# A change to a kernel

A Trainium2 kernel in raw Bass. Each change is traced through the code before it is run; then its result is given, and at the end why.

## The inputs

The reference program's inputs, by name, type and shape:

~~~text
x: float32 [128, 128, 64]
adj: float32 [128, 128, 128]
nodemask: float32 [128, 128]
L0_gnn_W1: float32 [128, 192]
L0_gnn_b1: float32 [192]
L0_gnn_W2: float32 [192, 64]
L0_gnn_b2: float32 [64]
L1_gnn_W0: float32 [64, 128]
L1_gnn_b0: float32 [128]
L1_gnn_W1: float32 [128, 128]
L1_gnn_b1: float32 [128]
L1_gnn_W2: float32 [128, 128]
L1_gnn_b2: float32 [128]
L1_gnn_Wout: float32 [128, 64]
L1_gnn_bout: float32 [64]
L2_gnn_weight: float32 [64, 64]
L2_gnn_bias: float32 [64]
L2_gnn_gamma: float32 [64]
L2_gnn_beta: float32 [64]
L3_gnn_t: float32 []
L3_gnn_W1: float32 [128, 64]
L3_gnn_b1: float32 [64]
L3_gnn_W2: float32 [64, 64]
L3_gnn_b2: float32 [64]
L3_gnn_E1: float32 [128, 64]
L3_gnn_be1: float32 [64]
L3_gnn_E2: float32 [64, 1]
L3_gnn_be2: float32 [1]
~~~

## The kernel

This version passes the check below. Parts that the changes do not touch are left out, as marked.

~~~python
import concourse.bass as bass
from concourse import mybir
from contextlib import ExitStack
F32 = mybir.dt.float32
F16 = mybir.dt.float16
I32 = mybir.dt.int32
ALU = mybir.AluOpType
ACT = mybir.ActivationFunctionType
AX = mybir.AxisListType
def gnn_stack_kernel(nc, a, out):
    B, N, F = a["x"].shape
    H = a["L0_gnn_W2"].shape[0]
    D1 = a["L1_gnn_W0"].shape[1]
    GS = 4
    NG = B // GS
    NI = NG // 2
    SU = 4
    SC = 2 * SU
    SS = 3
    SB = 2
    SW = 256
    MAXR = -(-N // SC)
# ... lines 23 to 29 stand in the diff
    NXC = B * F // XC
    GX = XC // F
    ctx = ExitStack()
    with ctx:
        def sb(name, shape, dt=F32):
            return ctx.enter_context(nc.sbuf_tensor(name, shape, dt))
        def sem(name):
            return ctx.enter_context(nc.semaphore(name))
        x = sb("x_all", [N, B * F])
        adjT = sb("adjT_all", [N, B * N])
        ident = sb("ident", [N, N])
        ident16 = sb("ident16", [N, N], F16)
        rankw = sb("rankw", [N, N], F16)
        ones16 = sb("ones16", [N, N], F16)
        ones = sb("ones", [N, N])
        key_i = sb("key_i", [N, MAXC + 1], I32)
        slot_key = sb("slot_key", [N, MAXC + 1])
        before16 = sb("before16", [N, N], F16)
        row_i = sb("row_i", [N, N], I32)
        row16 = sb("row16", [N, N], F16)
        row_slots = sb("row_slots", [N, N], F16)
        cand_i = sb("cand_i", [N, NC], I32)
        cand = sb("cand", [N, NC])
# ... lines 53 to 89 left out
        rstd = sb("rstd", [N, B])
        nmr = sb("nmr", [N, B])
        adj_in = sb("adj_in", [N, 2, GS * N])
        sgn = sb("sgn", [N, GS * N], F16)
        mask = sb("mask", [N, 2, GS * N], F16)
        CH = SC * N
        work = sb("work", [N, 2 * (B * F + 4 * XC)], F16)
        y = work[:, 0:2 * B * F].bitcast(F32)
        tmp = work[:, 2 * B * F:].bitcast(F32).rearrange("p (a c) -> p a c", c=XC)
        places = [0]
        def place(size):
            places[0] += size
            assert places[0] <= 2 * (B * F + 4 * XC)
            return work[:, places[0] - size:places[0]]
        onehot = place(2 * CH)
        onehot2 = place(SS * N)
        rs = place(2 * GS * CH).rearrange("p (u q t j) -> p u q t j", u=2, q=GS, t=SC)
        rs2 = place(2 * GS * SS * N).rearrange("p (u q t j) -> p u q t j", u=2, q=GS, t=SS)
        hostT = place(4 * GS * N).bitcast(F32).rearrange("p (u j) -> p u j", u=2)
        rankT = place(GS * N)
# ... lines 110 to 127 stand in the diff
        end = sb("end", [N, GS])
        shift = sb("shift", [N, GS])
        chunks = sb("chunks", [1, B], I32)
        neg_pad = sb("neg_pad", [N, 2, GS])
        h0 = sb("h0", [N, GS * F])
        hT0 = sb("hT0", [F + 1, 2, GS * N])
        ac32 = sb("ac32", [N, 4, 2 * H])
        ac_hi = sb("ac_hi", [N, 4, 2 * H], F16)
        ac_lo = sb("ac_lo", [N, 4, 2 * H], F16)
        acc = sb("acc", [N, 4, SU * H])
        hm2 = sb("hm2", [N, 2, 2 * N])
        hmTa = sb("hmTa", [N, 2, N])
        hmTb = sb("hmTb", [H - N + 1, 2, GS * N])
        SLOT = (1, 2, 4, 5)
        hn = onediff[:, 0:4 * 7 * F].bitcast(F32).rearrange("p (u f) -> p u f", u=2)
        msg = adj_in
        hid = acc[:, 0:2, 0:GS * N]
        upd = acc[:, 2:4, 0:GS * F]
        ss = sb("ss", [N, B])
        stat = acc[:, 2, GS * F:GS * F + 6 * F].rearrange("p (k f) -> p k f", f=F)
        slots = ctx.enter_context(nc.psum_tensor("slot_banks", [N, 4 * 512], F32))
        bank = [slots[:, n * 512:(n + 1) * 512] for n in range(4)]
        bank += [ctx.enter_context(nc.psum_tensor(f"bank{n}", [N, 512], F32)) for n in range(4, 8)]
# ... lines 151 to 175 left out
        def spread(ap, n):
            return ap.unsqueeze(0).broadcast_to([N, n])
# ... lines 178 to 209 left out
        def layernorm_scales(dve, n):
            v = nc.vector
            m0, q0, m1, q1 = (bn6[:, :, k] for k in (1, 2, 4, 5))
            v.tensor_tensor(msum[:, :], m0, m1, ALU.add)
            v.tensor_tensor(dif[:, :], m0, m1, ALU.subtract)
            v.tensor_tensor(var[:, :], q0, q1, ALU.add).then_inc(s_lnstep, 1)
            dve.wait_ge(s_lnstep, 2 * n - 1)
            v.scalar_tensor_tensor(out=dif[:, :], in0=dif[:, :], scalar=F / 4.0, in1=dif[:, :],
                                   op0=ALU.mult, op1=ALU.mult).then_inc(s_lnstep, 1)
            dve.wait_ge(s_lnstep, 2 * n)
            v.tensor_tensor(var[:, :], var[:, :], dif[:, :], ALU.add).then_inc(s_var64, 1)
# ... lines 221 to 223 left out
            v.scalar_tensor_tensor(out=nmr[:, :], in0=msum[:, :], scalar=-0.5, in1=rstd[:, :],
                                   op0=ALU.mult, op1=ALU.mult).then_inc(s_ln, 1)
        def stats(b):
            return nc.vector.bn_stats(bn6[:, ds(b, 1), :].rearrange("p a t -> p (a t)"), x[:, ds(b * F, F)])
        with nc.Block() as block:
# ... lines 229 to 237 left out
            def _(pool):
# ... lines 239 to 249 left out
                g.affine_select(out=rankw[:, :], in_=rankw[:, :], compare_op=ALU.is_ge, fill=0.0,
# ... lines 251 to 259 left out
                g.iota(cand_i[:, :], pattern=[[1, NC]], base=MINC, channel_multiplier=0)
                g.iota(key_i[:, :], pattern=[[SC, MAXC + 1]], base=int(KEY), channel_multiplier=0)\
# ... lines 262 to 279 left out
            def _(dve):
# ... lines 281 to 304 left out
                settled(v.tensor_tensor(wac[0:F, 0:H], w1a[:, :], w1b[:, :], ALU.add))
                v.tensor_copy(wac[0:F, H:2 * H], w1b[:, :])
                settled(v.tensor_scalar(wac[:, 0:H], wac[:, 0:H], -1.0, None, ALU.mult))
                v.tensor_reduce(wmax[0:F + 1, :], wac[:, :], AX.X, ALU.max, apply_absolute_value=True)\
                 .then_inc(s_wmax, 1)
                x_stats(2)
                dve.wait_ge(s_nmT, 1)
                v.tensor_copy(nm[:, :], bank[0][:, 0:B]).then_inc(s_nm, 1)
                dve.wait_ge(s_cnt, 1)
                settled(v.tensor_reduce(cnt_col[:, :], bank[1][:, 0:B], AX.X, ALU.add))
                v.reciprocal(rcnt[:, :], cnt_col[:, :])
                dve.wait_ge(s_wall, 1)
                settled(v.tensor_scalar(wmax_all[:, :], wmax_all[:, :], 2.0 ** -60, None, ALU.max))
                settled(v.tensor_scalar(wexp[:, :].bitcast(I32), wmax_all[:, :].bitcast(I32), 0x7F800000, None,
                                        ALU.bitwise_and))
                v.tensor_scalar(unscale[:, :], wexp[:, :], -(2.0 ** -8), None, ALU.mult)
                settled(v.reciprocal(wscale[:, :], wexp[:, :]))
                settled(v.tensor_scalar(wscale[:, :], wscale[:, :], 2.0 ** 8, None, ALU.mult))
                settled(v.tensor_scalar(wac[:, :], wac[:, :], wscale[0:F + 1, :], None, ALU.mult))
                dve.wait_ge(s_const, 1)
# ... lines 325 to 331 stand in the diff
        s_adjTp = sem("adj_transposed")
        s_sg = sem("sign_made")
        s_mask = sem("mask_made")
        s_rank = sem("ranks_made")
        s_rs = sem("ranks_copied")
        s_deg = sem("degree_row_copied")
        s_dc = sem("degree_columns_made")
# ... lines 339 to 344 stand in the diff
        s_host = sem("host_rows_ready")
        s_rkT = sem("transposed_ranks_made")
        s_rankT = sem("transposed_ranks_copied")
        s_hr = sem("host_ranks_made")
        s_hostT = sem("host_ranks_copied")
        s_rs2 = sem("host_slot_ranks_made")
        s_h = sem("h_normalised")
        s_hTp = sem("h_transposed")
        s_hT = sem("h_transpose_copied")
        s_AC = sem("AC_product_made")
        s_hi = sem("AC_high_part_made")
        s_lo = sem("AC_low_part_made")
        s_acc0 = sem("sum_initialised")
        s_G = sem("onehot_chunk_made")
        s_D = sem("onehot_difference_made")
        s_G2 = sem("shared_onehot_made")
        s_seed = sem("second_half_seeded")
        s_done = [sem(f"own_half{k}_gathered") for k in range(2)]
        s_free = [sem(f"own_half{k}_summed") for k in range(2)]
        s_done2 = sem("shared_slots_gathered")
# ... lines 365 to 372 left out
        pT, pU, pSmall = bank[6][:, 0:2 * N], bank[7][:, 0:F], bank[7][:, F:F + GS * NC]
# ... lines 374 to 376 left out
        def known(v):
            return isinstance(v, int)
# ... lines 379 to 383 left out
            last.then_inc(s_adjTp, 1)
        def pe_h(pe, g):
            for q in range(GS):
                last = nc.tensor.transpose(pH[0:F, q * N:(q + 1) * N], h0[:, q * F:(q + 1) * F], ident[:, :])
            last.then_inc(s_hTp, 1)
        def pe_rank(pe, g, p):
            pe.wait_ge(s_mask, g + 1)
            if known(g) and g == 0:
                pe.wait_ge(s_hT, 1)
            nc.tensor.matmul(pA3[:, :], rankw[:, :], mask[:, p, :], start=True, stop=True)
            nc.tensor.matmul(pDeg[:, :], ones16[:, :], mask[:, p, :], start=True, stop=True).then_inc(s_rank, 1)
        def pe_degrees(pe, g, p):
            pe.wait_ge(s_mask, g + 1)
            pe.wait_ge(s_host, g)
            for q in range(GS):
                last = nc.tensor.matmul(pSmall[:, q:q + 1], mask[:, p, q * N:(q + 1) * N], ones16[:, 0:1],
                                        start=True, stop=True)
            last.then_inc(s_dc, 1)
        def pe_sum_rows(pe, g):
            pe.wait_ge(s_rows, g + 1)
# ... lines 404 to 410 stand in the diff
            for q in range(GS):
                last = nc.tensor.matmul(pA3[:, q * N:(q + 1) * N], mask[:, p, q * N:(q + 1) * N], rankw[:, :],
                                        start=True, stop=True)
            last.then_inc(s_rkT, 1)
        def pe_host_ranks(pe, g, p):
            pe.wait_ge(s_rankT, g + 1)
            pe.wait_ge(s_host, g + 1)
            pe.wait_ge(s_deg, g + 1)
            nc.tensor.matmul(pA3[:, :].rearrange("p (q j) -> p q j", q=GS), ones16[:, :],
                             row_slots[:, :].unsqueeze(1).broadcast_to([N, GS, N]), start=True, stop=False)
            for q in range(GS):
                cols = slice(q * N, (q + 1) * N)
                nc.tensor.matmul(pA3[:, cols], rankT[:, cols], host[:, p, cols], start=False, stop=(q == GS - 1))
            for q in range(GS):
                cols = slice(q * N, (q + 1) * N)
                last = nc.tensor.matmul(pH[:, cols], host[:, p, cols], ident16[:, :], start=True, stop=True)
            last.then_inc(s_hr, 1)
        def pe_ac(pe, b, g, p, q):
            pe.wait_ge(s_hT, g + 1)
            pe.wait_ge(s_hi, b)
            if not (known(b) and b < 4):
                pe.wait_ge(s_hmT, b - 3)
            nc.tensor.matmul(pAC[:, 0:2 * H], hT0[:, p, q * N:(q + 1) * N], wac[:, :], start=True, stop=True)\
              .then_inc(s_AC, 1)
        def pe_transpose_sum(pe, b, g, p, q):
            pe.wait_ge(s_hm, b + 1)
            pe.wait_ge(s_hostT, g + 1)
            if not (known(b) and b + 4 > B):
                pe.wait_ge(s_hi, b + 4)
            else:
                pe.wait_ge(s_hmT, b)
            part = hostT[:, p, q * N:(q + 1) * N]
            pair = acc[:, q, 0:2 * H].rearrange("p (t h) -> p t h", t=2)
            for t in range(2):
                nc.tensor.matmul(pT[:, 0:N], pair[:, t, 0:N], ident[:, :], start=(t == 0), stop=False, is_transpose=True)
            nc.tensor.matmul(pT[:, 0:N], hm2[:, q % 2, 0:N], part, start=False, stop=True)
            for t in range(2):
                nc.tensor.matmul(pT[:, N:2 * N], acc[:, q, t * H + N:t * H + 2 * N], ident[:, :], start=(t == 0),
                                 stop=False, is_transpose=True)
            nc.tensor.matmul(pT[:, N:2 * N], hm2[:, q % 2, N:2 * N], part, start=False, stop=True).then_inc(s_T, 1)
        def pe_update(pe, b, g, p, q):
            pe.wait_ge(s_hmT, b + 1)
            pe.wait_ge(s_deg, g + 1)
            pe.wait_ge(s_x0, b)
            if known(b) and b == 0:
                pe.wait_ge(s_n, 2)
            nc.tensor.matmul(pU, hmTa[:, q % 2, :], w2a[:, :], start=True, stop=False)
            nc.tensor.matmul(pU, hmTb[:, p, q * N:(q + 1) * N], w2b[:, :], start=False, stop=True).then_inc(s_W2, 1)
        def pe_seeds(pair, count, node, q):
            for t in range(0, count, SB):
                for e, part in enumerate((ac_hi, ac_lo)):
                    n = SB if e == 0 else min(SB, count - t)
                    nc.tensor.matmul(unit(pair, t, n), node, part[:, q, 0:H].unsqueeze(1).broadcast_to([N, n, H]),
                                     start=(e == 0), stop=False)
        def pe_gathers(pair, count, hot, q, seeded=True):
            for t in range(count):
                for e, part in enumerate((ac_hi, ac_lo)):
                    last = nc.tensor.matmul(unit(pair, t, 1), hot(t), part[:, q, H:2 * H].unsqueeze(1),
                                            start=False, stop=(e == 1 and (t % SB == SB - 1 or t == count - 1)),
                                            skip_group_check=not seeded)
            return last
        def pe_half(pe, k, q, at, cnt, seed):
            pair = (q + k) % 2
            if seed:
                pe_seeds(pair, SU, ident16[:, :], q)
            if k == 0:
                pe.wait_ge(s_G, cnt)
            pe_gathers(pair, SU, lambda t: onehot[:, ds(at + (k * SU + t) * N, N)], q, seeded=seed)\
# ... lines 479 to 482 left out
        def pe_slots(pe, b, g, u, q, regs, first_done, halfway, between):
            cnt, prev, pos, later = regs
# ... lines 485 to 490 left out
            pe.wait_ge(s_n, g + 1)
            n = pe.value_load(chunks[0:1, ds(b, 1)], min_val=1, max_val=NC + 1)
            at = next_chunk()
            if not (known(b) and b == 0):
# ... lines 495 to 497 left out
            if not (known(b) and b == 0):
                pe.wait_ge(s_seed, b)
            pe_half(pe, 1, q, at, cnt, known(b) and b == 0)
            halfway()
# ... lines 502 to 510 left out
            pe.wait_ge(s_host, g + 1)
            pe.wait_ge(s_free[0], cnt)
            pe_seeds(q % 2, SS, host[:, u, q * N:(q + 1) * N], q)
            pe.wait_ge(s_G2, b + 1)
            pe_gathers(q % 2, SS, lambda t: onehot2[:, t * N:(t + 1) * N], q).then_inc(s_done2, 1)
        def around(i, body, *more):
            for u in range(2):
                g = 2 * i + u
                for q in range(GS):
                    nxt = None if known(g) and g == NG - 1 else g + 1
# ... lines 521 to 547 left out
        def act_rank(act, g, p, first, count):
            act.wait_ge(s_rank, g + 1)
            for t in range(first, first + count):
                last = nc.scalar.activation(rs[:, p, :, t, :], pA3[:, :].rearrange("p (q j) -> p q j", q=GS),
                                            ACT.Copy, bias=-float(t))
            if first + count == SC:
# ... lines 554 to 565 left out
        def act_host_slots(act, g, p):
            act.wait_ge(s_hostT, g + 1)
            for t in range(SS):
                last = nc.scalar.activation(rs2[:, p, :, t, :], ranks2.rearrange("p (q j) -> p q j", q=GS),
                                            ACT.Copy, bias=-float(t))
            last.then_inc(s_rs2, 1)
        def act_degrees(act, g, p, updates):
            act.wait_ge(s_rank, g + 1)
            if updates is not None:
                act.wait_ge(s_W2, updates)
            nc.scalar.activation(hmTb[F:F + 1, p, :], pDeg[F:F + 1, :], ACT.Copy).then_inc(s_deg, 1)
        def act_ac(act, b, q):
            act.wait_ge(s_AC, b + 1)
            if not (known(b) and b < 2):
                act.wait_ge(s_acc0, b - 1)
            if not (known(b) and b < 4):
# ... lines 582 to 584 left out
        def act_pads(act, b, g, p, q):
            act.wait_ge(s_n, g + 1)
            act.wait_ge(s_hi, b + 1)
            if not (known(b) and b < 4):
                act.wait_ge(s_hm, b - 3)
            nc.scalar.activation(acc[:, q, :].rearrange("p (t h) -> p t h", t=SU),
                                 ac32[:, q, 0:H].unsqueeze(1).broadcast_to([N, SU, H]), ACT.Relu,
                                 scale=neg_pad[:, p, q:q + 1]).then_inc(s_acc0, 1)
        def act_shared(act, b, q):
            if not (known(b) and b < 2):
                act.wait_ge(s_hm, b - 1)
            act.wait_ge(s_done2, b + 1)
            nc.scalar.activation(acc2[:, q % 2, :].rearrange("p (t h) -> p t h", t=SS), unit(q % 2, 0, SS),
                                 ACT.Relu, scale=-1.0).then_inc(s_free2, 1)
        def act_seed(act, b, q):
            act.wait_ge(s_hi, b + 1)
            act.wait_ge(s_free2, b)
            nc.scalar.activation(unit((q + 1) % 2, 0, SU), ac32[:, q, 0:H].unsqueeze(1).broadcast_to([N, SU, H]),
                                 ACT.Copy).then_inc(s_seed, 1)
        def act_sum(act, b, p, q):
            act.wait_ge(s_T, b + 1)
            nc.scalar.activation(hmTa[:, q % 2, :], pT[:, 0:N], ACT.Copy, scale=unscale[:, 0:1])
            nc.scalar.activation(hmTb[0:H - N, p, q * N:(q + 1) * N], pT[0:H - N, N:2 * N], ACT.Copy,
                                 scale=unscale[0:H - N, 0:1]).then_inc(s_hmT, 1)
# ... lines 609 to 625 stand in the diff
            v.tensor_scalar(over[:, :, :], pSmall.rearrange("p (q c) -> p q c", q=GS), float(N), None, ALU.is_gt)\
# ... lines 627 to 654 stand in the diff
            dve.wait_ge(s_host, g)
            nc.vector.tensor_copy(start[:, :], pSmall[:, 0:GS])
            nc.vector.tensor_tensor(end[:, :], pSmall[:, 0:GS], pieces[:, :], ALU.add)
            nc.vector.scalar_tensor_tensor(out=shift[:, :], in0=pSmall[:, 0:GS], scalar=float(SS), in1=own[:, :],
                                           op0=ALU.mult, op1=ALU.subtract).then_inc(s_first, 1)
# ... lines 660 to 673 stand in the diff
            nc.vector.tensor_scalar(onehot[:, ds(at, CH)], ranks.rearrange("p t j -> p (t j)"),
                                    slot_key[:, ds(key, 1)], None, ALU.is_equal).then_inc(s_G, 1)
        def dve_shared_onehot(dve, g, u, q):
            dve.wait_ge(s_rs2, g + 1)
            nc.vector.tensor_scalar(onehot2, rs2[:, u, q, :, :].rearrange("p t j -> p (t j)"),
                                    slot_key[:, 0:1], None, ALU.is_equal).then_inc(s_G2, 1)
        def dve_difference(dve, pos, old):
            at, at_old = (dve.snap(r, min_val=0, max_val=CH) for r in (pos, old))
            nc.vector.tensor_tensor(onediff[:, ds(at, CH)], onehot[:, ds(at, CH)], onehot[:, ds(at_old, CH)],
                                    ALU.subtract).then_inc(s_D, 1)
        def dve_half(k, q):
# ... lines 685 to 691 stand in the diff
            dve.reg_mov(prev, cnt)
            dve.reg_add(cnt, cnt, 1)
            with dve.Fori(0, n) as c:
                dve.reg_mov(old, pos)
# ... lines 696 to 701 stand in the diff
                dve_half(0, q)
                dve.wait_ge(s_done[1], prev)
                dve.wait_ge(s_free[0], prev)
                dve_half(1, q)
            if not (known(b) and b == B - 1):
                g1, p1, q1 = group_of(b, g, u, q, -1)
                dve.wait_ge(s_n, g1 + 1)
                dve.reg_load(count_reg, chunks[0:1, ds(b + 1, 1)])
            halfway()
            dve.wait_ge(s_done[0], cnt)
            dve.wait_ge(s_free[1], prev)
            dve_half(0, q)
            middle()
            dve_shared_onehot(dve, g, u, q)
            beside()
            dve.wait_ge(s_done[1], cnt)
# ... lines 718 to 727 stand in the diff
            dve.wait_ge(s_W2, b + 1)
            nc.vector.tensor_tensor(xb, pU, xb, ALU.add).then_inc(s_x0, 1)
        def dve_updated_stats(dve, b):
            if not (known(b) and b == 0):
                stats(b - 1)
        def pool_low(pool, b, q):
            pool.wait_ge(s_hi, b + 1)
            nc.gpsimd.tensor_tensor(ac_lo[:, q, :], ac32[:, q, :], ac_hi[:, q, :], ALU.subtract)\
              .then_inc(s_lo, 1)
        def pool_sum(pool, b, g, q, total, first):
            pool.wait_ge(s_n, g + 1)
            n = pool.value_load(chunks[0:1, ds(b, 1)], min_val=1, max_val=NC + 1)
            pool.reg_add(total, total, n)
            pool.wait_ge(s_free2, b + 1)
            if not (known(b) and b == B - 1):
                pool.reg_add(first, total, 1)
                pool.wait_ge(s_D, first)
            else:
                pool.reg_add(first, total, B)
                pool.wait_ge(s_free[1], first)
            nc.gpsimd.tensor_tensor(acc[:, q, 0:2 * H], acc[:, q, 0:2 * H], acc[:, q, 2 * H:4 * H], ALU.add)
            shared = acc2[:, q % 2, :]
            nc.gpsimd.tensor_tensor(shared[:, 0:H], shared[:, 0:H], shared[:, H:2 * H], ALU.add).then_inc(s_half, 1)
            pool.wait_ge(s_half, b + 1)
            nc.gpsimd.tensor_tensor(hm2[:, q % 2, 0:H], shared[:, 0:H], shared[:, 2 * H:3 * H], ALU.add).then_inc(s_hm, 1)
        with nc.Block() as block:
# ... lines 754 to 760 left out
            def _(pe):
                regs = [pe.alloc_register(f"pe_{r}")
                        for r in ("own_chunk", "own_chunk_before", "onehot_place", "difference")]
                pe.reg_mov(regs[0], 0)
                pe.reg_mov(regs[2], 0)
                pe.reg_mov(regs[3], 0)
# ... lines 767 to 777 left out
                def step(b, g, u, q, nxt, p, use):
                    def first_done():
                        if not (known(b) and b + 2 >= B):
                            pe_ac(pe, b + 2, *group_of(b, g, u, q, -2))
                    def halfway():
                        if nxt is not None:
# ... lines 784 to 794 left out
                        if not (known(b) and b < 2):
                            pe_update(pe, b - 2, *group_of(b, g, u, q, 2))
                    def between():
                        if not (known(b) and b < 1):
                            pe_transpose_sum(pe, b - 1, *group_of(b, g, u, q, 1))
                        if nxt is not None:
                            if q == 0:
                                if not (known(b) and b < 2):
# ... lines 803 to 807 left out
                    pe_slots(pe, b, g, u, q, regs, first_done, halfway, between)
# ... lines 809 to 813 left out
            def _(act):
# ... lines 815 to 818 left out
                act_rank(act, 0, 0, 0, SC)
# ... lines 820 to 826 left out
                def step(b, g, u, q, nxt, p, use):
                    if not (known(b) and b == 0):
                        act_shared(act, b - 1, (q + 3) % GS)
                        act_seed(act, b, q)
                    if q == 0 and not (known(g) and g == 0):
                        act_host_slots(act, g, u)
                    if not (known(b) and b + 2 >= B):
                        act_ac(act, b + 2, (q + 2) % GS)
                    if nxt is not None and q == 0:
                        act_adj(act, nxt, p)
                    if not (known(b) and b + 1 >= B):
                        act_pads(act, b + 1, *group_of(b, g, u, q, -1))
                    if nxt is not None:
                        if q == 1:
                            act_hT(act, nxt, p)
                            act_rank(act, nxt, p, 0, SC // 2)
                        if q == 2:
                            act_rank(act, nxt, p, SC // 2, SC // 2)
                            act_degrees(act, nxt, p, None if known(nxt) and nxt < 2 else GS * nxt - GS)
                        if q == 3:
                            act_rank_nodes(act, nxt)
                    if q == 3 and not (known(g) and g + 2 >= NG):
                        act_h(act, g + 2)
                    if not (known(b) and b < 1):
                        act_sum(act, b - 1, *group_of(b, g, u, q, 1)[1:])
                    if nxt is not None and q == 3:
                        act_host_ranks(act, nxt, p)
                all_iterations(act, step)
                act_shared(act, B - 1, 3)
                act_sum(act, B - 1, 1, 3)
            @block.vector
            def _(dve):
                regs = [dve.alloc_register(f"dve_{r}")
                        for r in ("own_chunk", "own_chunk_before", "onehot_place", "onehot_place_before", "later_chunks")]
                dve.reg_mov(regs[0], 0)
                dve.reg_mov(regs[2], 0)
                dve_rows(dve, 0)
                dve_full(dve, 0)
# ... lines 865 to 874 stand in the diff
                dve.wait_ge(s_n, 1)
                dve.reg_load(regs[4], chunks[0:1, 0:1])
                def step(b, g, u, q, nxt, p, use):
                    def halfway():
                        if not (known(b) and b < 2):
# ... lines 880 to 895 stand in the diff
                            dve_own(dve, nxt)
                    def summed():
                        if nxt is not None and q == 1:
                            dve_left(dve, nxt)
                    def late():
                        if nxt is not None:
# ... lines 902 to 914 stand in the diff
            @block.gpsimd
            def _(pool):
                total = pool.alloc_register("pool_differences")
                first = pool.alloc_register("pool_next_difference")
                pool.reg_mov(total, 0)
                pool_low(pool, 0, 0)
                pool_low(pool, 1, 1)
                def step(b, g, u, q, nxt, p, use):
                    if not (known(b) and b + 2 >= B):
                        pool_low(pool, b + 2, (q + 2) % GS)
                    pool_sum(pool, b, g, q, total, first)
                all_iterations(pool, step)
        s_hn1 = [sem(f"l1_h_normalised{u}") for u in range(2)]
        s_p1 = [sem(f"l1_stage_done{u}") for u in range(2)]
        s_c1 = [sem(f"l1_stage_copied{u}") for u in range(2)]
        s_t1 = [sem(f"l1_update_step{u}") for u in range(2)]
        s_bn1 = sem("layer2_stats_made")
        ST = 7
        s_one = sem("l1_ones_set")
        h1 = work[:, 0:4 * GS * (F + 1)].bitcast(F32).rearrange("p (u q f) -> p u q f", u=2, q=GS)
# ... lines 935 to 950 left out
        with nc.Block() as block:
# ... lines 952 to 1008 left out
            def _(pool):
# ... lines 1010 to 1012 left out
                with pool.Fori(0, NI) as i:
                    for u in range(2):
                        pool.wait_ge(s_p1[u], ST * i + ST - 1)
                        adj_g = adjT[:, ds(grp(u, i) * GS * N, GS * N)].rearrange("p (q j) -> p q j", q=GS)
                        g.tensor_tensor(adj_g, adj_g, ident[:, :].unsqueeze(1).broadcast_to([N, GS, N]), ALU.add)
            @block.vector
            def _(dve):
# ... lines 1020 to 1022 left out
                nc.vector.tensor_tensor(l3wa[0:F, 0:F], l3wa[0:F, 0:F], l3wd[:, :], ALU.subtract)
                nc.vector.tensor_tensor(l3wa[F:2 * F, F:2 * F], l3wa[F:2 * F, F:2 * F], l3wb[F:2 * F, 0:F], ALU.subtract)
# ... lines 1025 to 1028 left out
                def group_pair(i, before):
                    for st in (2, 4):
                        for u in range(2):
                            dve.wait_ge(s_p1[u], ST * i + st + 1)
                            bias = l1b1 if st == 2 else l1b2
                            nc.vector.tensor_tensor(
                                msg[:, u, :].rearrange("p (q d) -> p q d", q=GS),
                                l1_bank(u, st)[:, :].rearrange("p (q d) -> p q d", q=GS),
                                bias[:, :].unsqueeze(1).broadcast_to([N, GS, D1]), ALU.add).then_inc(s_c1[u], 1)
                        if before is not None:
# ... lines 1039 to 1045 left out
                    for u in range(2):
                        dve.wait_ge(s_p1[u], ST * i + ST)
                        nc.vector.tensor_tensor(up3[u], l1_bank(u, ST - 1)[:, 0:GS * F].rearrange("p (q f) -> p q f", q=GS),
                                                l1bo[:, :].unsqueeze(1).broadcast_to([N, GS, F]), ALU.add)\
                          .then_inc(s_c1[u], 1)
                    for u in range(2):
                        dve.wait_ge(s_c1[u], ST * i + ST)
                        nc.vector.tensor_tensor(up3[u], up3[u],
                                                nm[:, ds(GS * grp(u, i), GS)].unsqueeze(2).broadcast_to([N, GS, F]),
                                                ALU.mult).then_inc(s_t1[u], 1)
                    for u in range(2):
                        xg = x[:, ds(GS * grp(u, i) * F, GS * F)]
                        dve.wait_ge(s_t1[u], 2 * i + 1)
                        nc.vector.tensor_tensor(xg, xg, upd[:, u, :], ALU.add).then_inc(s_t1[u], 1)
# ... lines 1060 to 1076 left out
        def following(i, u):
            if u == 0:
                return i, 1
            return None if known(i) and i == NI - 1 else (i + 1, 0)
        def preceding(i, u):
            if u == 1:
                return i, 0
            return None if known(i) and i == 0 else (i - 1, 1)
        with nc.Block() as block:
            @block.tensor
            def _(pe):
# ... lines 1088 to 1097 left out
                def product(i, u):
                    pe.wait_ge(s_aggs2[u], i + 1)
                    if not (known(i) and i == 0):
# ... lines 1101 to 1105 left out
                def pair(i):
                    for u in range(2):
                        ahead = following(i, u)
                        if ahead is not None:
# ... lines 1110 to 1126 left out
            def _(dve):
# ... lines 1128 to 1133 left out
                def write_y(i, u):
                    b0 = GS * grp(u, i)
                    dve.wait_ge(s_lin2[u], i + 1)
                    v.tensor_tensor(y[:, ds(b0 * F, GS * F)].rearrange("p (q f) -> p q f", q=GS),
                                    bank[4 * u + 1][:, 0:GS * F].rearrange("p (q f) -> p q f", q=GS),
                                    l2b[:, :].unsqueeze(1).broadcast_to([N, GS, F]), ALU.add).then_inc(s_y2[u], 1)
# ... lines 1140 to 1146 left out
                def pair(i):
                    for u in range(2):
                        ahead = following(i, u)
                        if ahead is not None:
                            copy_sums(*ahead)
                        before = preceding(i, u)
                        if before is not None:
# ... lines 1154 to 1160 left out
                v.tensor_tensor(dif[:, :], m0, m0, ALU.mult)
                v.tensor_tensor(msum[:, :], m1, m1, ALU.mult)
                v.tensor_tensor(var[:, :], q0, q1, ALU.add).then_inc(s_sq, 1)
                dve.wait_ge(s_sq, 2)
                v.tensor_tensor(dif[:, :], dif[:, :], msum[:, :], ALU.add).then_inc(s_sq, 1)
                dve.wait_ge(s_sq, 3)
                v.scalar_tensor_tensor(out=ss[:, :], in0=dif[:, :], scalar=F / 2.0, in1=var[:, :],
                                       op0=ALU.mult, op1=ALU.add).then_inc(s_sq, 1)
# ... lines 1169 to 1193 left out
        def per_graph(t, c):
            return t[:, ds(c * GX, GX)].unsqueeze(2).broadcast_to([N, GX, F])
        def per_feature(t):
            return t.unsqueeze(1).broadcast_to([N, GX, F])
        def normalise(eng, ops, k):
            with eng.Fori(0, NXC // 2) as n:
                c = 2 * n + k
                ops.tensor_tensor(g3(yc(c)), g3(yc(c)), per_graph(ss, c), ALU.mult).then_inc(s_y[k], 1)
        def centre(eng, ops, k):
            with eng.Fori(0, NXC // 2) as n:
                c = 2 * n + k
                ops.tensor_tensor(g3(yc(c)), g3(yc(c)), per_feature(stat[:, 1, :]), ALU.subtract).then_inc(s_d[k], 1)
        with nc.Block() as block:
# ... lines 1207 to 1222 left out
            def _(dve):
# ... lines 1224 to 1235 left out
                v.tensor_tensor(blk, bank[0][0:GX, :], block_mask, ALU.mult).then_inc(s_blk, 1)
                dve.wait_ge(s_tot, 1)
                settled(v.tensor_reduce(stat[:, 0, :], bank[1][:, :].rearrange("p (g f) -> p f g", f=F), AX.X, ALU.add))
                v.tensor_scalar(stat[:, 1, :], stat[:, 0, :], rcnt[:, :], None, ALU.mult).then_inc(s_mean, 1)
# ... lines 1240 to 1242 left out
                v.tensor_tensor(blk, bank[2][0:GX, :], block_mask, ALU.mult).then_inc(s_blk, 1)
                dve.wait_ge(s_tot, 2)
                settled(v.tensor_reduce(stat[:, 2, :], bank[3][:, :].rearrange("p (g f) -> p f g", f=F), AX.X, ALU.add))
                settled(v.tensor_scalar(stat[:, 3, :], stat[:, 2, :], rcnt[:, :], None, ALU.mult))
                dve.wait_ge(s_var, 1)
                settled(v.reciprocal(stat[:, 5, :], stat[:, 4, :]))
                settled(v.tensor_tensor(stat[:, 5, :], stat[:, 5, :], gamma[:, :], ALU.mult))
                def scale(c):
                    v.tensor_tensor(g3(yc(c)), g3(yc(c)), per_feature(stat[:, 5, :]), ALU.mult).then_inc(s_ya, 1)
# ... lines 1252 to 1258 left out
                for c in range(NXC):
                    if c + AHEAD < NXC:
                        scale(c + AHEAD)
                    if c % 2 == 0:
                        dve.wait_ge(s_yc, c + 1)
                        v.tensor_tensor(xc(c), xc(c), yc(c), ALU.add).then_inc(s_xn[0], 1)
# ... lines 1265 to 1287 left out
            def _(pool):
# ... lines 1289 to 1291 left out
                g.affine_select(out=block_mask, in_=block_mask, compare_op=ALU.is_ge, fill=0.0,
                                base=0, pattern=[[1, XC]], channel_multiplier=-F).then_inc(s_cutmask, 1)
                pool.wait_ge(s_cutmask, 2)
                g.affine_select(out=block_mask, in_=block_mask, compare_op=ALU.is_ge, fill=0.0,
# ... lines 1296 to 1300 left out
                def shift_chunk(c):
                    pool.wait_ge(s_ya, c + 1)
                    g.tensor_tensor(g3(yc(c)), g3(yc(c)), per_feature(beta[:, :]), ALU.add).then_inc(s_yb, 1)
                for c in range(AHEAD):
                    shift_chunk(c)
                for c in range(NXC):
                    if c + AHEAD < NXC:
                        shift_chunk(c + AHEAD)
                    if c % 2 == 1:
                        pool.wait_ge(s_yc, c + 1)
                        g.tensor_tensor(xc(c), xc(c), yc(c), ALU.add).then_inc(s_xn[1], 1)
# ... lines 1312 to 1320 left out
        with nc.Block() as block:
            @block.tensor
            def _(pe):
# ... lines 1324 to 1341 left out
                def product(i, u):
                    pe.wait_ge(s_tanh[u], i + 1)
                    if not (known(i) and i == 0):
# ... lines 1345 to 1349 left out
                def pair(i):
                    for u in range(2):
                        ahead, behind = following(i, u), preceding(i, u)
                        if ahead is not None:
                            neighbours(*ahead)
                        hidden(i, u)
                        if behind is not None:
# ... lines 1357 to 1380 left out
            def _(dve):
# ... lines 1382 to 1385 left out
                def update(i, u):
                    if not (known(i) and i == 0):
                        dve.wait_ge(s_out[u], 16 * i)
                    v.tensor_tensor(upd[:, u, :].rearrange("p (q f) -> p q f", q=GS),
                                    x[:, ds(GS * grp(u, i) * F, GS * F)].rearrange("p (q f) -> p q f", q=GS),
                                    l3b2[:, :].unsqueeze(1).broadcast_to([N, GS, F]), ALU.add).then_inc(s_xb[u], 1)
                    dve.wait_ge(s_dh[u], i + 1)
                    dve.wait_ge(s_xb[u], i + 1)
                    v.tensor_tensor(upd[:, u, :], bank[4 * u + 2][:, 0:GS * F], upd[:, u, :], ALU.add)\
                     .then_inc(s_new[u], 1)
                def pair(i):
                    for u in range(2):
                        ahead, behind = following(i, u), preceding(i, u)
                        if ahead is not None:
                            copy_sums(*ahead)
                        if behind is not None:
# ... lines 1402 to 1435 left out
~~~

## The check

Each version is built for the chip and then run in the instruction-level simulator with its race detector on. The run must end, and the outputs must be finite and agree with the reference within bounds. A version can fail by a data race, a semaphore race, a deadlock, NaN or inf, wrong values, a read of memory that it has not written, or a refusal by the build. The simulator fills memory that was never written with NaN and refuses most reads of bytes that still belong to an earlier tile. The race detector takes semaphore waits and drains, with what follows from them, as order. Queue order serves between TensorE's matmuls and transposes, except in the row-tile case below; on another engine it does not order a compute instruction's write after an earlier compute instruction's read, whatever the distance. It also counts as data races, when nothing orders them, two engines on one PSUM bank and 32-partition quadrant, reads included; two matmuls from different row tiles of one tiling mode into one bank and quadrant; and two Pool instructions in which different Q7 cores both read or both write the same 16 partitions, the cores being counted from each operand's start partition. A wait on an engine's compute instruction covers its earlier compute instructions. Most reads of SBUF or PSUM bytes last written under another tensor's name are refused, padding included.

## Change 1, to the kernel above

~~~diff
--- before.py
+++ after.py
@@ -23,7 +23,7 @@
     MINC = 2
     NC = MAXR - MINC
     MAXC = MAXR
-    DIV, SH = 21846, 16
+    WHOLE = 1.5 * 2.0 ** 23
     EPS = 1e-5
     KEY = 257.0
     XC = 512
@@ -110,18 +110,16 @@
         acc2 = place(4 * SS * H).bitcast(F32).rearrange("p (u c) -> p u c", u=2)
         onediff = sb("onediff", [N, 2 * CH], F16)
         host = sb("host", [N, 2, GS * N], F16)
-        past = place(GS * N)
         ranks2 = place(GS * N)
         degp = sb("degp", [N, GS])
         over = sb("over", [N, GS, NC])
-        over_i = sb("over_i", [N, GS, NC], I32)
-        rows_i = sb("rows_i", [N, GS, NC], I32)
+        rounded = sb("rounded", [N, GS, NC])
         rows_or = sb("rows_or", [N, GS, NC], F16)
         nfull = sb("nfull", [N, GS])
         own = sb("own", [N, GS])
         left = sb("left", [N, GS])
-        left_i = sb("left_i", [N, GS], I32)
-        pieces_i = sb("pieces_i", [N, GS], I32)
+        least = sb("least", [N, GS])
+        whole = sb("whole", [N, GS])
         pieces = sb("pieces", [N, GS], F16)
         pad = sb("pad", [N, GS])
         start = sb("start", [N, GS])
@@ -325,7 +323,7 @@
                 v.tensor_copy(slot_key[:, :], key_i[:, :])
                 v.tensor_copy(row16[:, :], row_i[:, :])
                 v.tensor_scalar(row_slots[0:1, :], row_i[0:1, :], -float(SS), None, ALU.mult)
-                v.tensor_scalar(cand[:, :], cand_i[:, :], float(SC), None, ALU.mult)
+                v.tensor_scalar(cand[:, :], cand_i[:, :], float(SC) / SS, -1.0 / SS, ALU.mult, ALU.add)
                 x_stats(3)
                 dve.wait_ge(s_bn, 4)
                 layernorm_scales(dve, 1)
@@ -339,6 +337,9 @@
         s_rows = sem("rows_per_candidate_made")
         s_sum = sem("rows_per_candidate_summed")
         s_nop = sem("slot_count_step")
+        s_degp = sem("degrees_copied")
+        s_pieces = sem("pieces_counted")
+        s_from = sem("rows_from_first_made")
         s_n = sem("slot_counts_ready")
         s_st = sem("first_host_rows_made")
         s_first = sem("first_host_rows_copied")
@@ -404,7 +405,7 @@
             nc.tensor.matmul(pSmall, ones16[:, :], rows_or[:, :, :].rearrange("p q c -> p (q c)"),
                              start=True, stop=True).then_inc(s_sum, 1)
         def pe_first_rows(pe, g):
-            pe.wait_ge(s_n, g + 1)
+            pe.wait_ge(s_pieces, g + 1)
             nc.tensor.matmul(pSmall[:, 0:GS], before16[:, :], pieces[:, :], start=True, stop=True).then_inc(s_st, 1)
         def pe_rank_nodes(pe, g, p):
             pe.wait_ge(s_rs, g + 1)
@@ -609,17 +610,14 @@
         def dve_rows(dve, g):
             v = nc.vector
             dve.wait_ge(s_dc, g + 1)
-            v.tensor_scalar(degp[:, :], pSmall[:, 0:GS], float(SS - 1), None, ALU.add).then_inc(s_nop, 1)
-            dve.wait_ge(s_nop, 12 * g + 1)
-            v.tensor_tensor(over[:, :, :], degp[:, :].unsqueeze(2).broadcast_to([N, GS, NC]),
-                            cand[:, :].unsqueeze(1).broadcast_to([N, GS, NC]), ALU.subtract).then_inc(s_nop, 1)
-            dve.wait_ge(s_nop, 12 * g + 2)
-            v.tensor_scalar(over_i[:, :, :], over[:, :, :], float(SS - 1), float(DIV), ALU.max, ALU.mult)\
-             .then_inc(s_nop, 1)
-            dve.wait_ge(s_nop, 12 * g + 3)
-            v.tensor_scalar(rows_i[:, :, :], over_i[:, :, :], SH, None, ALU.arith_shift_right).then_inc(s_nop, 1)
-            dve.wait_ge(s_nop, 12 * g + 4)
-            v.tensor_copy(rows_or[:, :, :], rows_i[:, :, :]).then_inc(s_rows, 1)
+            v.scalar_tensor_tensor(out=over[:, :, :], in0=pSmall[:, 0:GS].unsqueeze(2).broadcast_to([N, GS, NC]),
+                                   scalar=1.0 / SS, in1=cand[:, :].unsqueeze(1).broadcast_to([N, GS, NC]),
+                                   op0=ALU.mult, op1=ALU.subtract).then_inc(s_nop, 1)
+            v.tensor_scalar(degp[:, :], pSmall[:, 0:GS], float(SS - 1), None, ALU.add).then_inc(s_degp, 1)
+            dve.wait_ge(s_nop, 9 * g + 1)
+            v.tensor_scalar(rounded[:, :, :], over[:, :, :], 1.0 / SS, WHOLE, ALU.max, ALU.add).then_inc(s_nop, 1)
+            dve.wait_ge(s_nop, 9 * g + 2)
+            v.tensor_scalar(rows_or[:, :, :], rounded[:, :, :], WHOLE, None, ALU.subtract).then_inc(s_rows, 1)
         def dve_full(dve, g):
             v = nc.vector
             dve.wait_ge(s_sum, g + 1)
@@ -627,28 +625,34 @@
              .then_inc(s_nop, 1)
         def dve_count_full(dve, g):
             v = nc.vector
-            dve.wait_ge(s_nop, 12 * g + 5)
+            dve.wait_ge(s_nop, 9 * g + 3)
             v.tensor_reduce(nfull[:, :], over[:, :, :], AX.X, ALU.add).then_inc(s_nop, 1)
         def dve_own(dve, g):
             v = nc.vector
-            dve.wait_ge(s_nop, 12 * g + 6)
+            dve.wait_ge(s_nop, 9 * g + 4)
             v.tensor_scalar(chunks[:, ds(g * GS, GS)], nfull[0:1, :], 1.0, None, ALU.add)
             v.tensor_scalar(own[:, :], nfull[:, :], float(SC), float(SC * MINC), ALU.mult, ALU.add).then_inc(s_nop, 1)
         def dve_left(dve, g):
             v = nc.vector
-            dve.wait_ge(s_nop, 12 * g + 7)
+            dve.wait_ge(s_degp, g + 1)
+            dve.wait_ge(s_nop, 9 * g + 5)
             v.tensor_tensor(left[:, :], degp[:, :], own[:, :], ALU.subtract).then_inc(s_nop, 1)
-        def dve_pieces(dve, g, p):
+        def dve_pieces(dve, g):
             v = nc.vector
-            dve.wait_ge(s_nop, 12 * g + 8)
-            v.tensor_scalar(left_i[:, :], left[:, :], float(SS - 1), float(DIV), ALU.max, ALU.mult).then_inc(s_nop, 1)
-            dve.wait_ge(s_nop, 12 * g + 9)
-            v.tensor_scalar(pieces_i[:, :], left_i[:, :], SH, None, ALU.arith_shift_right).then_inc(s_nop, 1)
-            dve.wait_ge(s_nop, 12 * g + 10)
-            v.tensor_copy(pieces[:, :], pieces_i[:, :])
-            v.scalar_tensor_tensor(out=pad[:, :], in0=pieces_i[:, :], scalar=-float(SS), in1=left[:, :],
+            dve.wait_ge(s_nop, 9 * g + 6)
+            v.tensor_scalar(least[:, :], left[:, :], float(SS - 1), -1.0, ALU.max, ALU.add).then_inc(s_nop, 1)
+            dve.wait_ge(s_nop, 9 * g + 7)
+            v.tensor_scalar(whole[:, :], least[:, :], 1.0 / SS, WHOLE, ALU.mult, ALU.add).then_inc(s_nop, 1)
+            dve.wait_ge(s_nop, 9 * g + 8)
+            v.tensor_scalar(pieces[:, :], whole[:, :], WHOLE, None, ALU.subtract).then_inc(s_pieces, 1)
+        def dve_pads(dve, g, p):
+            v = nc.vector
+            dve.wait_ge(s_pieces, g + 1)
+            v.scalar_tensor_tensor(out=pad[:, :], in0=pieces[:, :], scalar=-float(SS), in1=left[:, :],
                                    op0=ALU.mult, op1=ALU.add).then_inc(s_nop, 1)
-            dve.wait_ge(s_nop, 12 * g + 11)
+        def dve_neg_pads(dve, g, p):
+            v = nc.vector
+            dve.wait_ge(s_nop, 9 * g + 9)
             v.tensor_scalar(neg_pad[:, p, :], pad[:, :], -float(SS - 1), 1.0 / SU, ALU.add, ALU.mult).then_inc(s_n, 1)
         def dve_first_rows(dve, g, p):
             dve.wait_ge(s_st, g + 1)
@@ -660,14 +664,16 @@
         def dve_from_first(dve, g, p):
             dve.wait_ge(s_first, g + 1)
             for q in range(GS):
-                nc.vector.tensor_scalar(host[:, p, q * N:(q + 1) * N], row16[:, :], start[:, q:q + 1], None, ALU.is_ge)
-        def dve_past_last(dve, g):
+                last = nc.vector.tensor_scalar(host[:, p, q * N:(q + 1) * N], row16[:, :], start[:, q:q + 1], None,
+                                               ALU.is_ge)
+            last.then_inc(s_from, 1)
+        def dve_host_rows(dve, g, p):
+            dve.wait_ge(s_from, g + 1)
             for q in range(GS):
-                last = nc.vector.tensor_scalar(past[:, q * N:(q + 1) * N], row16[:, :], end[:, q:q + 1], None, ALU.is_ge)
-            last.then_inc(s_nop, 1)
-        def dve_host_rows(dve, g, p):
-            dve.wait_ge(s_nop, 12 * g + 12)
-            nc.vector.tensor_tensor(host[:, p, :], host[:, p, :], past, ALU.subtract).then_inc(s_host, 1)
+                rows = host[:, p, q * N:(q + 1) * N]
+                last = nc.vector.scalar_tensor_tensor(out=rows, in0=row16[:, :], scalar=end[:, q:q + 1], in1=rows,
+                                                      op0=ALU.is_lt, op1=ALU.mult)
+            last.then_inc(s_host, 1)
         def dve_onehot(dve, ranks, key, pos):
             dve.reg_alu(pos, pos, CH, ALU.bitwise_xor)
             at = dve.snap(pos, min_val=0, max_val=CH)
@@ -685,7 +691,7 @@
             sums = acc[:, q, :].rearrange("p (t h) -> p t h", t=SU)
             nc.vector.scalar_tensor_tensor(out=sums, in0=unit((q + k) % 2, 0, SU), scalar=0.0, in1=sums,
                                            op0=ALU.min, op1=ALU.add).then_inc(s_free[k], 1)
-        def dve_slots(dve, b, g, u, q, regs, halfway, middle, beside, summed, late):
+        def dve_slots(dve, b, g, u, q, regs, gap, halfway, middle, beside, summed, late):
             cnt, prev, pos, old, count_reg = regs
             n = dve.snap(count_reg, min_val=1, max_val=NC + 1)
             dve.wait_ge(s_acc0, b + 1)
@@ -696,6 +702,7 @@
                 dve_onehot(dve, rs[:, u, q, :, :], c + 1, pos)
                 dve.reg_mov(prev, cnt)
                 dve.reg_add(cnt, cnt, 1)
+                gap()
                 dve.wait_ge(s_G, cnt)
                 dve_difference(dve, pos, old)
                 dve.wait_ge(s_done[0], prev)
@@ -718,10 +725,10 @@
             dve.wait_ge(s_free[0], cnt)
             dve_half(1, q)
             summed()
+            late()
             if not (known(b) and b == B - 1):
                 dve.wait_ge(s_rs, g1 + 1)
                 dve_onehot(dve, rs[:, p1, q1, :, :], 0, pos)
-            late()
         def dve_update(dve, b):
             xb = x[:, ds(b * F, F)]
             dve.wait_ge(s_x0, b)
@@ -865,10 +872,11 @@
                 dve_count_full(dve, 0)
                 dve_own(dve, 0)
                 dve_left(dve, 0)
-                dve_pieces(dve, 0, 0)
+                dve_pieces(dve, 0)
+                dve_pads(dve, 0, 0)
+                dve_neg_pads(dve, 0, 0)
                 dve_first_rows(dve, 0, 0)
                 dve_from_first(dve, 0, 0)
-                dve_past_last(dve, 0)
                 dve_host_rows(dve, 0, 0)
                 dve.wait_ge(s_rs, 1)
                 dve_onehot(dve, rs[:, 0, 0, :, :], 0, regs[2])
@@ -880,16 +888,15 @@
                             dve_update(dve, b - 2)
                         if nxt is not None and q == 1:
                             dve_full(dve, nxt)
-                        if nxt is not None and q == 3:
-                            dve_past_last(dve, nxt)
-                        if not (known(b) and b < 2):
-                            dve_updated_stats(dve, b - 2)
+                        if nxt is not None and q == 2:
+                            dve_pads(dve, nxt, p)
                         if nxt is not None and q == 3:
                             dve_host_rows(dve, nxt, p)
                     def middle():
                         if nxt is not None and q == 1:
                             dve_count_full(dve, nxt)
                         if nxt is not None and q == 2:
+                            dve_neg_pads(dve, nxt, p)
                             dve_first_rows(dve, nxt, p)
                     def beside():
                         if nxt is not None and q == 1:
@@ -902,13 +909,17 @@
                             if q == 0:
                                 dve_rows(dve, nxt)
                             if q == 1:
-                                dve_pieces(dve, nxt, p)
+                                dve_pieces(dve, nxt)
                             if q == 2:
                                 dve_from_first(dve, nxt, p)
-                    dve_slots(dve, b, g, u, q, regs, halfway, middle, beside, summed, late)
+                    def gap():
+                        if not (known(b) and b < 3):
+                            dve_updated_stats(dve, b - 2)
+                    dve_slots(dve, b, g, u, q, regs, gap, halfway, middle, beside, summed, late)
                 all_iterations(dve, step, prefetch_back_edge=True)
                 for b in range(B - 2, B):
                     dve_update(dve, b)
+                for b in range(B - 2, B):
                     dve_updated_stats(dve, b)
                 dve.wait_ge(s_x0, B)
                 stats(B - 1).then_inc(s_bn0, 1)
~~~

### Trace

1. The hunks, in order.
 - Constants: `DIV, SH` go, `WHOLE = 1.5 * 2.0 ** 23` comes.
 - Buffers: `past`, `over_i`, `rows_i`, `left_i`, `pieces_i` go; `rounded` [N,GS,NC], `least` and `whole` [N,GS] come, all F32. Later places in `work` move down by GS*N.
 - `cand`: scale SC/SS, then -1/SS.
 - Semaphores `s_degp`, `s_pieces`, `s_from` are added.
 - `pe_first_rows` waits on `s_pieces` instead of `s_n`.
 - `dve_rows`: over straight from `pSmall` (bank 7), then magic-number rounding; `s_nop` period 12 becomes 9.
 - `dve_full` to `dve_left`: new counts. `dve_pieces` splits into `dve_pieces`, `dve_pads`, `dve_neg_pads`; the last increments `s_n`.
 - Host rows: `dve_past_last` goes; one `scalar_tensor_tensor` per q rewrites `host`.
 - `dve_slots`: `gap()` is inside the chunk loop; `late()` precedes the next one-hot.
 - Prologue of group 0 follows the split.
 - Step: `dve_pads` in halfway at q=2, `dve_neg_pads` in middle at q=2, stats in `gap`, tail reordered.

2. Row-count arithmetic. With d = deg - 8c, SS = 3, `over` = (d+1)/3, clipped below at 1/3. Adding 1.5*2^23 rounds to an integer: d<=0 gives 0, d=1 gives 2/3 to 1, d=3 gives 4/3 to 1, d=4 gives 5/3 to 2, d=6 gives 7/3 to 2. The old floor(max(d+2,2)/3) gives 0, 1, 1, 2, 2. Fractions are only 0, 1/3, 2/3, so small fp32 error in 1/SS cannot cross one half. The rounded value is stored in F32 and WHOLE is exact. This agrees.

3. Pieces arithmetic. m = max(left,2); the new value rounds (m-1)/3: m=2 gives 0, 3 gives 1, 5 gives 1, 6 gives 2. floor(m/3) gives the same. `pad` = left - 3*pieces is exact with fp16 pieces, small integers. No wrong value here.

4. Operands. `over`'s instruction has one PSUM tensor input (`pSmall`) and one SBUF input. The Trainium skill's PSUM page allows at most one PSUM tensor input on VectorE, and reads of any dtype. The fp16 outputs go to SBUF. The host-row instruction takes `end[:, q:q+1]`, an F32 [N,1] pointer, and writes in place element for element. Legal.

5. `s_nop` for group g: over +1, rounded +2, full +3, count +4, own +5, left +6, least +7, whole +8, pad +9. Waits: 9g+1 and 9g+2 in rows, +3 in count, +4 own, +5 left, +6, +7, +8 pieces, +9 in `dve_neg_pads`. For g=0 the last wait is 9, for g=1 it is 18. Each is met by the increment just before it, and all increments come from DVE in program order. No gap in the count.

6. Does `degp`'s read of `pSmall` meet the PE's overwrite? `pe_sum_rows` waits `s_rows, g + 1`, incremented by `rows_or`, issued after `degp`. A wait on an engine's compute instruction covers earlier compute instructions of that engine, so the bank 7 read is finished. `dve_left` waits `s_degp, g + 1` before reading `degp`. Closed.

7. Is stats in the chunk loop ordered? At step b it runs `stats(b-3)` n times. `dve_update(b-3)` ran in step b-1's halfway; afterwards DVE waited `s_free[0], cnt`, which its own later `dve_half(0, q)` increments. That covers the x write. Between two trips, the loop's `s_free[0], prev` wait stands after a `dve_half(0, q)` issued after stats, so the repeated `bn6` writes are ordered. Steps 3..B-1 give graphs 0..B-4, and the tail gives B-3, B-2, B-1. In the tail, `dve_update(B-1)` waits `s_x0, B-1`, before `stats(B-2)`. Closed.

8. Host rows. `dve_from_first` increments `s_from` at its last q, and `dve_host_rows` waits `s_from, g + 1` before its in-place read. `end` was written before `s_first`, which `dve_from_first` waited for. Closed.

9. Moving `s_n`: who waits on it, and when is it now raised? In the old code the increment for nxt came in `dve_pieces`, in `late()` at q=1. Now `dve_neg_pads(dve, nxt, p)` is in `middle()` at q=2. For group 1 this is DVE step b=2 (g=0, q=2), and it takes `s_n` from 1 to 2.

10. Ordinary waiters for group 1 first: `act_pads(b+1=4)` is in act step 3, DVE's `dve.wait_ge(s_n, g1 + 1)` with g1=1 is in step 3, and `pe_slots` and `pool_sum` wait at b=4. All lie after step 2's middle, so these are satisfiable.

11. One waiter is out of that pattern. `pe_update` contains `if known(b) and b == 0: pe.wait_ge(s_n, 2)`. It is called as `pe_update(pe, b - 2, ...)` in the PE's halfway, first at step b=2, for graph 0. The guards such as `known(b) and b < 2` require the first steps to have known b; otherwise step 0 would update graph -2. So this wait is emitted: graph 0's update needs `s_n` >= 2 before its matmuls and `.then_inc(s_W2, 1)`.

12. The DVE at step b=2. Its chunk loop runs, then `halfway()`. The first entry there is `dve_update(dve, b - 2)`, that is graph 0, with `dve.wait_ge(s_W2, b + 1)` = `s_W2` >= 1. The first `s_W2` increment is pe_update(0)'s. Only after that would come `dve_pads` (q=2), `dve_half(0, q)` and then `middle()` with `dve_neg_pads`.

13. The loop closes: DVE waits for `s_W2` >= 1 in halfway; the PE holds that back for `s_n` >= 2; `s_n` is 1, from the prologue's `dve_neg_pads(dve, 0, 0)`, and its next increment stands behind the DVE's wait. DVE executes its waits in its own stream order, so it cannot reach `middle()`. Could `pe_first_rows`'s new wait help? It only lets group 1's first rows be computed; it raises `s_st`, not `s_W2` or `s_n`. In the old code `s_n` reached 2 in step 1's late, so the same wait was satisfied.

14. Remaining places before step 2. Group 0's prologue runs pieces, pads, neg_pads, first rows, in order, with `s_pieces` = 1 raised ahead of `s_st`'s wait. `late()` ahead of the one-hot at step 1 raises `s_pieces` to 2 after the DVE read of `pSmall` in full, so no new bank 7 overlap appears there. The PE's exact position for `pe_first_rows` is left out; its wait on `s_pieces` is satisfied in step 1 regardless. No earlier fault shows in the printed lines.

15. Weighing: arithmetic, counts, stats order and operands hold. The cycle in step 13 does not depend on timing and is met at the third graph, before the first update. The forecast is a deadlock between the DVE's `s_W2` wait and the PE's `s_n, 2` wait.

Verdict before the run: it deadlocks (chance of passing: 3 in 100).

### Result

The version deadlocked.

~~~text
DeadlockException: Deadlock detected!
simulate(): machine quiescent with 17 timeline(s) still parked — deadlock:
  Core 0: PE waits for DVE, DVE waits for PE.
  The program has branches, so an instruction said to be still to come may never run.
  Core 0: PE is stuck at I-903 (Matmult, kernel.py:458): slot_counts_ready (Sem135) is 1 and must be >= 2. DVE I-6457 (TensorScalarPtr, kernel.py:656) would add 1, but comes 4 instructions after I-6450, where DVE is stuck; 4 more instructions would add to it.
  Core 0: DVE is stuck at I-6450 (TensorTensor, kernel.py:736): layer0_update_made (Sem165) is 0 and must be >= 1. PE I-904 (Matmult, kernel.py:459) would add 1, but comes 1 instruction after I-903, where PE is stuck; 23 more instructions would add to it.
  Core 0: SP is stuck at I-11224 (FusedRegOps, just before kernel.py:202): adj_tr
~~~

## Trying a fix

Step 13 found this cycle. I-903, the line 458 matmul, needs `slot_counts_ready` at 2; the 1 that I-6457 would add stands behind I-6450, which waits for `layer0_update_made` from I-904. The repair needs a group 1 signal raised before DVE step 2: `s_pieces` at 2.

~~~diff
--- before.py
+++ after.py
@@ -455,5 +455,5 @@
             pe.wait_ge(s_x0, b)
             if known(b) and b == 0:
-                pe.wait_ge(s_n, 2)
+                pe.wait_ge(s_pieces, 2)
             nc.tensor.matmul(pU, hmTa[:, q % 2, :], w2a[:, :], start=True, stop=False)
             nc.tensor.matmul(pU, hmTb[:, p, q * N:(q + 1) * N], w2b[:, :], start=False, stop=True).then_inc(s_W2, 1)
~~~

`dve_pieces` for group 1 raises `s_pieces` to 2 in `late()` of step 1, before the DVE can wait for `s_W2`. The wait still covers `dve_full`'s read of bank 7, and `pe_update` reads neither `neg_pad` nor `chunks`, so nothing from the later `s_n` is lost. Other printed waits on `s_n` come after step 2's `middle()`. The remaining risk is a race or a count in left-out lines that the deadlock hid. Chance of passing: 88 in 100.

The patched version passed the check.

The pass confirms that `s_pieces` at 2 breaks the cycle; the patched version was not run on a chip. It cures the fault and keeps the whole change. "Other printed waits on `s_n`" does not hold for the waits on group 0's count: `pe_slots` waits for 1 already in step 0. The pass does not show that the wait is needed: `pe.wait_ge(s_G, cnt)` likely covers `dve_full`, though some PE lines are left out. Moving `dve_neg_pads` earlier would undo part of the change.

## Why change 1 failed

Each engine passes its own waits in stream order, which the message and the code both show. Before the change `s_n` reached 2 in step 1's `late()`, ahead of the DVE's wait for graph 0's update, so the PE's guarded wait was met.

A chip would hang too: these are real semaphore waits, and the Trainium skill's page on debugging hangs lists unsatisfiable waits as a cause.

The trace in hindsight. The forecast was right. Steps 9 to 13 decided it, and they hold. Recounted: `s_nop` makes 9 increments per group, and both roundings agree with the old floors at the values tried. Step 11 inferred the known first steps from the guards, since the iteration helper is left out; the message confirms it by the stuck I-903. Step 14 left the position of `pe_first_rows` open, which the message does not settle. The patched version keeps the new arithmetic, the moved `s_n` increment and the stats in `gap`, so its pass shows that together they satisfy the simulator's check.

To carry over. When an increment moves later in an engine's stream, list every wait on that semaphore, including ones under a first-iteration guard, and check that the engine can reach the increment without needing work held behind any wait that needs that same increment.
